# A change to a kernel

A Trainium2 kernel in Tile for eight cores. Each change is traced through the code before it is run; then its result is given, and at the end why.

## The kernel

This version passes the check below. Lines that stand in the diff are not repeated here, as marked.

~~~python
from concourse import mybir
import concourse.bass as bass
from concourse.masks import make_identity
F32 = mybir.dt.float32
BF = mybir.dt.bfloat16
U16 = mybir.dt.uint16
I32 = mybir.dt.int32
U32 = mybir.dt.uint32
ALU = mybir.AluOpType
ACT = mybir.ActivationFunctionType
AX = mybir.AxisListType
GROUP = [list(range(8))]
def input_shard_spec():
    eight = ("core_a", "core_b", "hbm")
    return {
        "x": (("core_a", "core_b"), "hbm", None),
        "ctx_768": (("core_a", "core_b"), None, None),
        "L0_ffn_w_gate": (eight, None),
        "L0_ffn_w_up": (eight, None),
        "L0_ffn_w_down": (eight, None),
    }
def kernel(tc, ins, outs):
    nc = tc.nc
    out = outs[0]
    x, ctx = ins["x"], ins["ctx_768"]
    Wq, Wk, Wv = ins["L0_xattn_Wq"], ins["L0_xattn_Wk"], ins["L0_xattn_Wv"]
    Wo, bo = ins["L0_xattn_Wo"], ins["L0_xattn_bo"]
    wg, wu, wd = ins["L0_ffn_w_gate"], ins["L0_ffn_w_up"], ins["L0_ffn_w_down"]
    T, MR = 4, 26
    E = mybir.EngineType
    dve, act = nc.vector.tensor_copy, nc.scalar.copy
    EPS = 1e-5
    def bcast(ap, n):
# ... lines 34 to 41 stand in the diff
        ctx_a = cp.tile([128, 192], BF, name="ctx_a")
        ctx_b = cp.tile([MR, 192], BF, name="ctx_b")
        wk_sb = cp.tile([96, 2, 1024], BF, name="wk_sb")
        wq_sb = cp.tile([128, 2, 1024], BF, name="wq_sb")
# ... lines 46 to 116 stand in the diff
        def make_ctxT():
            tp = pf.tile([128, 2, 256], BF, name="ff")
            for k in range(2):
                nc.tensor.transpose(tp[0:96, k, 0:128], ctx_a[:, k * 96:(k + 1) * 96], ident[:])
                nc.tensor.transpose(tp[0:96, k, 128:154], ctx_b[:, k * 96:(k + 1) * 96], ident[0:MR, 0:MR])
            nc.scalar.copy(ctxT[:], tp[0:96, :, 0:154])
# ... lines 123 to 202 stand in the diff
            for i in range(2):
                c = q2 * 2 + i
                for k in range(2):
                    nc.tensor.matmul(pq[:, i, :], lhsT=wq_sb[:, k, c * 128:(c + 1) * 128], rhs=xnT[:, k, n0:n0 + 256],
                                     start=(k == 0), stop=(k == 1))
            eng(qTs[hh][:, q2 * 2:q2 * 2 + 2, :], pq[:])
        def dots(hh, g):
            qT, etM = qTs[hh], etMs[hh]
            c = 2 * g
            pdd = [pd.tile([128, 2, 256], F32, name="dd") for _ in range(2)]
            for u in range(2):
                for i in range(2):
                    nc.tensor.matmul(pdd[i][:, u, :], lhsT=kT[64 * i:64 * (i + 1), c + u, :],
                                     rhs=qT[64 * i:64 * (i + 1), c + u, :], start=True, stop=True)
            for i in range(2):
                nc.scalar.activation(etM[:, 2 * c + i:2 * c + i + 3:2, :], pdd[i][:], ACT.Exp, scale=0.125)
        def dots_rem(hh, g2):
            pr = pd.tile([128, 2, 256], F32, name="dd")
            for gi in range(2):
                for i in range(2):
                    c = g2 * 4 + gi * 2 + i
                    nc.tensor.matmul(pr[64 * i:64 * (i + 1), gi, :], lhsT=kR[:, c, :], rhs=qTs[hh][:, c, :], start=True, stop=True)
            nc.scalar.activation(etRs[hh][:, g2 * 2:g2 * 2 + 2, :], pr[:], ACT.Exp, scale=0.125)
        def av(hh, g):
            pas = []
            for t in range(2):
                ts = slice(t * 128, (t + 1) * 128)
                pa = pqa.tile([128, 260], F32, name="qa")
                nc.tensor.matmul(pa[:], lhsT=etRs[hh][:, g, ts], rhs=vR[:, g].rearrange("p j d -> p (j d)"),
                                 start=True, stop=False, skip_group_check=True)
                for j in range(4):
                    h = 4 * g + j
# ... lines 235 to 267 stand in the diff
            yield
            nc.vector.tensor_tensor(n[:], n[:], m[:], op=ALU.add)
            yield
            nc.vector.tensor_tensor(n[:], n[:], m[:], op=ALU.subtract)
            yield
            nc.vector.tensor_tensor(v(dst), v(n[:]), bj(sb[:]), op=ALU.mult)
            yield
        w_all = cp.tile([128, 8, 544], BF, name="w_all")
        w_q = cp.tile([128, 704], BF, name="w_q")
        wb = wt[:].rearrange("p (b j) -> p b j", j=16)
        w_s = cp.tile([128, 44], F32, name="w_s")
        w_r = cp.tile([128, 44], F32, name="w_r")
        w_n = cp.tile([128, 704], F32, name="w_n")
        w_m = cp.tile([128, 704], F32, name="w_m")
        def wquant1():
            w_amax = cp.tile([128, 44], F32, name="w_amax")
            nc.vector.tensor_reduce(out=w_amax[:], in_=wb, axis=AX.X, op=ALU.max, apply_absolute_value=True)
            yield
            nc.vector.tensor_scalar(w_s[:], w_amax[:], 1.0 / 6.0, 1e-12, op0=ALU.mult, op1=ALU.max)
            yield
            nc.vector.reciprocal(w_r[:], w_s[:])
            yield
            nc.vector.tensor_scalar(w_r[:], w_r[:], 1.0 - 2.0 ** -22, None, op0=ALU.mult)
            nc.gpsimd.tensor_tensor(w_n[:].rearrange("p (b j) -> p b j", j=16), wb, bcast(w_r[:], 16), op=ALU.mult)
            yield
        def wquant2():
            nc.vector.tensor_scalar(w_m[:].bitcast(U32), w_n[:].bitcast(U32), 0x7F800000, None, op0=ALU.bitwise_and)
            yield
            nc.vector.tensor_scalar(w_m[:], w_m[:], 1.0, 1.5 * 2.0 ** 22, op0=ALU.max, op1=ALU.mult)
            nc.gpsimd.tensor_tensor(w_n[:], w_n[:], w_m[:], op=ALU.add)
            nc.gpsimd.tensor_tensor(w_n[:], w_n[:], w_m[:], op=ALU.subtract)
            yield
        def wquant3():
            nc.vector.tensor_tensor(
                w_q[0:88, 0:512].rearrange("p (w j b) -> p w b j", w=2, j=16),
                w_n[0:88, 0:512].rearrange("p (w b j) -> p w b j", w=2, j=16),
                bcast(w_s[0:88, 0:32].rearrange("p (w b) -> p w b", w=2), 16), op=ALU.mult)
            nc.vector.tensor_tensor(
                w_q[96:128, :].rearrange("p (j b) -> p b j", j=16),
                w_n[96:128, :].rearrange("p (b j) -> p b j", j=16),
                bcast(w_s[96:128, :], 16), op=ALU.mult)
        def wshare():
            tp = pf.tile([128, 544], BF, name="ff")
            for i in range(4):
                nc.tensor.transpose(tp[:, i * 88:(i + 1) * 88], w_q[0:88, i * 128:(i + 1) * 128], ident[0:88, 0:88])
            for i in range(6):
                w = 128 if i < 5 else 64
                nc.tensor.transpose(tp[0:w, 352 + i * 32:352 + (i + 1) * 32], w_q[96:128, i * 128:i * 128 + w],
                                    ident[96:128, 96:128])
            nc.vector.tensor_copy(w_mine[:, 0:512], tp[:, 0:512])
            nc.vector.tensor_copy(w_mine[0:64, 512:544], tp[0:64, 512:544])
# ... lines 319 to 412 stand in the diff
                for g in list(gens):
                    if next(g, gens) is gens:
                        gens.remove(g)
        def step(g, n=1):
# ... lines 417 to 506 stand in the diff
~~~

## The check

Each version is built for the chip and then run in the instruction-level simulator with its race detector on. The run must end, and the outputs must be finite and agree with the reference within bounds. A version can fail by a data race, a semaphore race, a deadlock, NaN or inf, wrong values, a read of memory that it has not written, or a refusal by the build. The simulator fills memory that was never written with NaN and refuses most reads of bytes that still belong to an earlier tile. Tile gives a tile its slot at its first write; tiles of one tag take their slots in the order in which the code first writes them, while other ready work may be reordered; a deadlock over slots is found when the kernel is built. The race detector takes semaphore waits and drains, with what follows from them, as order. Queue order serves between TensorE's matmuls and transposes, except in the row-tile case below; on another engine it does not order a compute instruction's write after an earlier compute instruction's read, whatever the distance. It also counts as data races, when nothing orders them, two engines on one PSUM bank and 32-partition quadrant, reads included; two matmuls from different row tiles of one tiling mode into one bank and quadrant; and two Pool instructions in which different Q7 cores both read or both write the same 16 partitions, the cores being counted from each operand's start partition. A wait on an engine's compute instruction covers its earlier compute instructions. Most reads of SBUF or PSUM bytes last written under another tensor's name are refused, padding included.

## Change 1, to the kernel above

~~~diff
--- before.py
+++ after.py
@@ -34,8 +34,9 @@
         return ap.unsqueeze(len(ap.shape)).broadcast_to(list(ap.shape) + [n])
     with tc.sbuf_pool(name="const", bufs=1) as cp, tc.sbuf_pool(name="work", bufs=2) as wp, \
             tc.tile_pool(name="pd", bufs=3, space=bass.MemoryType.PSUM) as pd, \
-            tc.tile_pool(name="pq", bufs=3, space=bass.MemoryType.PSUM) as pqa, \
+            tc.tile_pool(name="pq", bufs=2, space=bass.MemoryType.PSUM) as pqa, \
             tc.tile_pool(name="pf", bufs=2, space=bass.MemoryType.PSUM) as pf, \
+            tc.tile_pool(name="pw", bufs=1, space=bass.MemoryType.PSUM) as pw_, \
             nc.allow_low_precision("bf16 working precision"):
         x_sb = cp.tile([128, T, 256], BF, name="x_sb")
         xv = x[0].rearrange("(t p) c -> p t c", p=128)
@@ -46,71 +47,73 @@
         wv_sb = cp.tile([96, 2, 1024], BF, name="wv_sb")
         wo_sb = cp.tile([128, 8, 256], BF, name="wo_sb")
         wt = cp.tile([128, 704], BF, name="wt")
-        bo_sb = cp.tile([128, 256], BF, name="bo_sb")
+        bo_sb = cp.tile([1, 256], BF, name="bo_sb")
+        junk = cp.tile([128, 512], BF, name="junk")
+        nc.vector.memset(junk[:], 0.0)
+        nc.vector.memset(wt[64:128, :], 0.0)
+        nc.vector.memset(wt[0:64, 512:704], 0.0)
         nc.sync.dma_start(out=x_sb[:, 0:2], in_=xv[:, 0:2])
         nc.scalar.dma_start(out=ctx_a[:], in_=ctx[0, 0:128, :])
-        nc.gpsimd.dma_start(out=ctx_b[:], in_=ctx[0, 128:154, :])
+        nc.scalar.dma_start(out=ctx_b[:], in_=ctx[0, 128:154, :])
         nc.scalar.dma_start(out=wk_sb[:], in_=Wk.rearrange("(k p) d -> p k d", p=96))
         nc.sync.dma_start(out=wq_sb[:], in_=Wq.rearrange("(k p) d -> p k d", p=128))
         nc.sync.dma_start(out=x_sb[:, 2:4], in_=xv[:, 2:4])
-        nc.vector.memset(wt[64:128, :], 0.0)
-        nc.vector.memset(wt[0:64, 512:704], 0.0)
-        nc.gpsimd.dma_start(out=wt[0:88, 0:256], in_=wg[:, :])
-        nc.gpsimd.dma_start(out=wt[0:88, 256:512], in_=wu[:, :])
-        nc.gpsimd.dma_start(out=wt[96:128, :], in_=wd[:, :])
+        nc.sync.dma_start(out=wt[0:88, 0:256], in_=wg[:, :])
+        nc.sync.dma_start(out=wt[0:88, 256:512], in_=wu[:, :])
+        nc.sync.dma_start(out=wt[96:128, :], in_=wd[:, :])
         nc.sync.dma_start(out=wv_sb[:], in_=Wv.rearrange("(k p) d -> p k d", p=96))
         nc.sync.dma_start(out=wo_sb[:], in_=Wo.rearrange("(k p) d -> p k d", p=128))
-        nc.gpsimd.dma_start(out=bo_sb[:], in_=bo[:].unsqueeze(0).broadcast_to([128, 256]))
+        nc.sync.dma_start(out=bo_sb[:], in_=bo[:].unsqueeze(0))
         ident = cp.tile([128, 128], BF, name="ident")
+        make_identity(nc, ident[:])
         mhalf = cp.tile([128, 1], F32, name="mhalf")
-        junk = cp.tile([128, 512], BF, name="junk")
         kR = cp.tile([128, 8, 64], BF, name="kR")
         ctxR = cp.tile([96, 2, 4, 32], BF, name="ctxR")
         vM = cp.tile([128, 16, 65], BF, name="vM")
         vR = cp.tile([128, 4, 4, 65], BF, name="vR")
         w_mine = cp.tile([128, 544], BF, name="w_mine")
-        nc.vector.memset(junk[:], 0.0)
+        ones = cp.tile([128, 128], BF, name="ones")
         nc.vector.memset(mhalf[:], -0.5)
-        make_identity(nc, ident[:])
+        nc.vector.memset(kR[:], 0.0)
         nc.vector.memset(ctxR[:], 0.0)
-        nc.vector.memset(kR[:], 0.0)
-        nc.vector.memset(vR[:], 0.0)
+        nc.gpsimd.memset(w_mine[64:128, 512:544], 0.0)
+        nc.gpsimd.memset(vR[:], 0.0)
         nc.gpsimd.memset(vM[:, :, 64:65], 1.0)
         for j in range(4):
             nc.gpsimd.memset(vR[32 * j:32 * j + MR, :, j, 64:65], 1.0)
-        nc.vector.memset(w_mine[:], 0.0)
-        pj = pd.tile([128, 512], F32, name="dd")
-        for _ in range(7):
-            nc.tensor.matmul(pj[:], lhsT=junk[:, 0:128], rhs=junk[:], start=True, stop=True)
-        def rstd_of(mv, n, name):
-            ve = wp.tile([128, n], F32, name=name + "_ve")
+        nc.gpsimd.memset(ones[:], 1.0)
+        pj = pw_.tile([128, 512], F32, name="pj")
+        def warm(n):
+            for _ in range(n):
+                nc.tensor.matmul(pj[:], lhsT=junk[:, 0:128], rhs=junk[:], start=True, stop=True)
+        def rstd_of(mv, rs, n):
+            ve = wp.tile([128, n], F32, name=f"ve{n}")
             nc.vector.tensor_scalar(ve[:], mv[:, :, 1], EPS, None, op0=ALU.add)
-            rs = wp.tile([128, n], F32, name=name + "_rs")
             nc.gpsimd.tensor_tensor(rs[:], ve[:], mhalf[:].broadcast_to([128, n]), op=ALU.pow)
-            return rs
         xnT = cp.tile([128, 2, 512], BF, name="xnT")
         ln1 = {}
         def ln1_stats(hh):
             mv = cp.tile([128, 2, 2], F32, name=f"mv1{hh}")
             st = cp.tile([128, 2, 6], F32, name=f"st1{hh}")
+            rs = cp.tile([128, 2], F32, name=f"rs1{hh}")
             for u in range(2):
                 nc.vector.bn_stats(st[:, u, :], x_sb[:, hh * 2 + u, :])
             for u in range(2):
                 nc.vector.bn_aggr(mv[:, u, :], st[:, u, :])
-            ln1[hh] = (mv, rstd_of(mv, 2, "ln1"))
+            rstd_of(mv, rs, 2)
+            ln1[hh] = [mv, rs]
         def ln1_apply(hh):
             mv, rs = ln1[hh]
-            xns = []
             for u in range(2):
-                t = hh * 2 + u
                 xn = wp.tile([128, 256], BF, name="xn")
-                nc.vector.tensor_scalar(xn[:], x_sb[:, t, :], mv[:, u, 0:1], rs[:, u:u + 1],
+                nc.vector.tensor_scalar(xn[:], x_sb[:, hh * 2 + u, :], mv[:, u, 0:1], rs[:, u:u + 1],
                                         op0=ALU.subtract, op1=ALU.mult)
-                xns.append(xn)
+                ln1[hh].append(xn)
+        def ln1_tr(hh):
             tp = pf.tile([128, 2, 2, 128], BF, name="ff")
             for u in range(2):
                 for k in range(2):
-                    nc.tensor.transpose(tp[:, k, u, :], xns[u][:, k * 128:(k + 1) * 128], ident[:])
+                    nc.tensor.transpose(tp[:, k, u, :], ln1[hh][2 + u][:, k * 128:(k + 1) * 128], ident[:])
             nc.vector.tensor_copy(xnT[:, :, hh * 256:(hh + 1) * 256], tp[:].rearrange("p k u n -> p k (u n)"))
         ctxT = cp.tile([96, 2, 154], BF, name="ctxT")
         kT = cp.tile([128, 8, 128], BF, name="kT")
@@ -123,80 +126,34 @@
         def make_ctxR():
             for k in range(2):
                 nc.vector.tensor_copy(ctxR[:, k, :, 0:MR], ctxT[:, k, 128:154].unsqueeze(1).broadcast_to([96, 4, MR]))
-        def make_k():
-            for c0 in range(0, 8, 2):
-                pk = pf.tile([128, 2, 256], F32, name="ff")
-                for c in (c0, c0 + 1):
-                    for k in range(2):
-                        nc.tensor.matmul(pk[:, c - c0, 0:154], lhsT=wk_sb[:, k, c * 128:(c + 1) * 128], rhs=ctxT[:, k, :],
-                                         start=(k == 0), stop=(k == 1))
-                nc.scalar.copy(kT[:, c0:c0 + 2, :], pk[:, :, 0:128])
-                nc.scalar.copy(kR[0:64, c0:c0 + 2, 0:MR], pk[0:64, :, 128:154])
-                nc.scalar.copy(kR[64:128, c0:c0 + 2, 32:32 + MR], pk[64:128, :, 128:154])
+        def make_k(g, pool, tag):
+            c0 = 2 * g
+            pk = pool.tile([128, 2, 256], F32, name=tag)
+            for c in (c0, c0 + 1):
+                for k in range(2):
+                    nc.tensor.matmul(pk[:, c - c0, 0:154], lhsT=wk_sb[:, k, c * 128:(c + 1) * 128], rhs=ctxT[:, k, :],
+                                     start=(k == 0), stop=(k == 1))
+            nc.scalar.copy(kT[:, c0:c0 + 2, :], pk[:, :, 0:128])
+            nc.vector.tensor_copy(kR[0:64, c0:c0 + 2, 0:MR], pk[0:64, :, 128:154])
+            nc.vector.tensor_copy(kR[64:128, c0:c0 + 2, 32:32 + MR], pk[64:128, :, 128:154])
         def make_v(hf):
             pv = pf.tile([128, 512], F32, name="ff")
             for k in range(2):
                 nc.tensor.matmul(pv[:], lhsT=ctxT[:, k, 0:128], rhs=wv_sb[:, k, hf * 512:(hf + 1) * 512],
                                  start=(k == 0), stop=(k == 1))
             nc.vector.tensor_copy(vM[:, hf * 8:(hf + 1) * 8, 0:64], pv[:].rearrange("p (h d) -> p h d", d=64))
-            pv = pf.tile([128, 512], F32, name="ff")
+            pv2 = pf.tile([128, 512], F32, name="ff")
             for k in range(2):
-                nc.tensor.matmul(pv[:], lhsT=ctxR[:, k].rearrange("p a b -> p (a b)"),
+                nc.tensor.matmul(pv2[:], lhsT=ctxR[:, k].rearrange("p j m -> p (j m)"),
                                  rhs=wv_sb[:, k, hf * 512:(hf + 1) * 512], start=(k == 0), stop=(k == 1))
-            pv4 = pv[:].rearrange("p (g j d) -> p g j d", g=2, j=4)
+            pv4 = pv2[:].rearrange("p (g j d) -> p g j d", g=2, j=4)
             for j in range(4):
                 nc.vector.tensor_copy(vR[32 * j:32 * (j + 1), hf * 2:hf * 2 + 2, j, 0:64], pv4[32 * j:32 * (j + 1), :, j, :])
         attn = cp.tile([128, T, 1024], BF, name="attn")
         qTs = [cp.tile([128, 8, 256], BF, name=f"qT{i}") for i in range(2)]
         etMs = [cp.tile([128, 16, 256], BF, name=f"etM{i}") for i in range(2)]
         etRs = [cp.tile([128, 4, 256], BF, name=f"etR{i}") for i in range(2)]
-        rall = [cp.tile([128, 2, 4, 4], F32, name=f"rall{i}") for i in range(2)]
-        ones = cp.tile([128, 1], BF, name="ones")
-        nc.gpsimd.memset(ones[:], 1.0)
-        def guard(hh):
-            rv = rall[hh][:].rearrange("p t g j -> p (t g j)")
-            ok = wp.tile([128, 32], F32, name="ok")
-            ok2 = wp.tile([128, 32], BF, name="ok2")
-            ok3 = wp.tile([128, 32], F32, name="ok3")
-            nc.gpsimd.tensor_scalar(ok[:], rv, 1e-30, None, op0=ALU.is_gt)
-            nc.gpsimd.tensor_scalar(ok3[:], rv, 1e30, None, op0=ALU.is_lt)
-            nc.gpsimd.tensor_tensor(ok2[:], ok[:], ok3[:], op=ALU.mult)
-            pc = pf.tile([1, 32], F32, name="ff")
-            nc.tensor.matmul(pc[:], lhsT=ones[:], rhs=ok2[:], start=True, stop=True)
-            cnt = cp.tile([1, 1], I32, name=f"cnt{hh}")
-            nc.vector.tensor_reduce(out=cnt[:], in_=pc[:], axis=AX.X, op=ALU.add)
-            return nc.values_load(cnt[:], engines=[E.PE, E.Activation, E.DVE], min_val=0, max_val=4096)
-        def fallback(hh):
-            for t in range(2):
-                ts = slice(t * 128, (t + 1) * 128)
-                for g in range(4):
-                    er = wp.tile([128, 4, 32], BF, name="er")
-                    nc.vector.memset(er[:], 0.0)
-                    for j in range(4):
-                        h = 4 * g + j
-                        i, c = h % 2, h // 2
-                        hp = slice(64 * i, 64 * (i + 1))
-                        pdd = pd.tile([128, 160], F32, name="dd")
-                        nc.tensor.matmul(pdd[:, 0:128], lhsT=qTs[hh][hp, c, ts], rhs=kT[hp, c, :], start=True, stop=True)
-                        nc.tensor.matmul(pdd[:, 128:160], lhsT=qTs[hh][hp, c, ts], rhs=kR[hp, c, 32 * i:32 * i + 32],
-                                         start=True, stop=True)
-                        mx = wp.tile([128, 1], F32, name="mx")
-                        nc.vector.tensor_reduce(out=mx[:], in_=pdd[:, 0:128 + MR], axis=AX.X, op=ALU.max)
-                        nc.vector.tensor_scalar(mx[:], mx[:], -0.125, None, op0=ALU.mult)
-                        em = wp.tile([128, 128], BF, name="em")
-                        nc.scalar.activation(em[:], pdd[:, 0:128], ACT.Exp, scale=0.125, bias=mx[:])
-                        nc.scalar.activation(er[:, j, 0:MR], pdd[:, 128:128 + MR], ACT.Exp, scale=0.125, bias=mx[:])
-                        tp = pf.tile([128, 128], BF, name="ff")
-                        nc.tensor.transpose(tp[:], em[:], ident[:])
-                        nc.vector.tensor_copy(etMs[hh][:, h, ts], tp[:])
-                    tp = pf.tile([128, 128], BF, name="ff")
-                    nc.tensor.transpose(tp[:], er[:].rearrange("p j m -> p (j m)"), ident[:])
-                    nc.vector.tensor_copy(etRs[hh][:, g, ts], tp[:])
-            for g in range(4):
-                av(hh, g)
-        def check_half(hh):
-            with tc.If(guard(hh) < 4096):
-                fallback(hh)
+        rall = cp.tile([128, T, 4, 4], F32, name="rall")
         def q_proj(hh, q2, eng):
             n0 = hh * 256
             pq = pqa.tile([128, 2, 256], F32, name="qa")
@@ -235,33 +192,71 @@
                     nc.tensor.matmul(pa[:, j * 65:(j + 1) * 65], lhsT=etMs[hh][:, h, ts], rhs=vM[:, h, :], start=False,
                                      stop=(j == 3), skip_group_check=True)
                 pas.append(pa[:].rearrange("p (j d) -> p j d", j=4))
-            rrs = []
             for t in range(2):
-                rr = rall[hh][:, t, g, :]
-                nc.vector.reciprocal(rr, pas[t][:, :, 64])
-                rrs.append(rr)
+                nc.vector.reciprocal(rall[:, 2 * hh + t, g, :], pas[t][:, :, 64])
             for t in range(2):
                 nc.vector.tensor_tensor(attn[:, hh * 2 + t, g * 256:(g + 1) * 256].rearrange("p (j d) -> p j d", j=4),
-                                        pas[t][:, :, 0:64], bcast(rrs[t], 64), op=ALU.mult)
-        def quant(dst, src, B, nm):
-            amax = wp.tile([128, B], F32, name=nm + "am")
-            nc.vector.tensor_reduce(out=amax[:], in_=src.rearrange("p (j b) -> p b j", j=16), axis=AX.X, op=ALU.max,
+                                        pas[t][:, :, 0:64], bcast(rall[:, 2 * hh + t, g, :], 64), op=ALU.mult)
+        def guard():
+            rv = rall[:].rearrange("p t g j -> p (t g j)")
+            ok = [wp.tile([128, 64], F32, name=f"ok{i}") for i in range(2)]
+            ok2 = wp.tile([128, 64], BF, name="ok2")
+            nc.gpsimd.tensor_scalar(ok[0][:], rv, 1e-30, None, op0=ALU.is_gt)
+            nc.gpsimd.tensor_scalar(ok[1][:], rv, 1e30, None, op0=ALU.is_lt)
+            nc.gpsimd.tensor_tensor(ok2[:], ok[0][:], ok[1][:], op=ALU.mult)
+            pc = pf.tile([1, 64], F32, name="ff")
+            nc.tensor.matmul(pc[:], lhsT=ones[:, 0:1], rhs=ok2[:], start=True, stop=True)
+            cnt = cp.tile([1, 1], I32, name="cnt")
+            nc.vector.tensor_reduce(out=cnt[:], in_=pc[:], axis=AX.X, op=ALU.add)
+            return cnt
+        def fallback(hh):
+            for t in range(2):
+                ts = slice(t * 128, (t + 1) * 128)
+                for g in range(4):
+                    er = wp.tile([128, 4, 32], BF, name="er")
+                    nc.vector.memset(er[:], 0.0)
+                    for j in range(4):
+                        h = 4 * g + j
+                        i, c = h % 2, h // 2
+                        hp = slice(64 * i, 64 * (i + 1))
+                        pdd = pd.tile([128, 160], F32, name="dd")
+                        nc.tensor.matmul(pdd[:, 0:128], lhsT=qTs[hh][hp, c, ts], rhs=kT[hp, c, :], start=True, stop=True)
+                        nc.tensor.matmul(pdd[:, 128:160], lhsT=qTs[hh][hp, c, ts], rhs=kR[hp, c, 32 * i:32 * i + 32],
+                                         start=True, stop=True)
+                        mx = wp.tile([128, 1], F32, name="mx")
+                        nc.vector.tensor_reduce(out=mx[:], in_=pdd[:, 0:128 + MR], axis=AX.X, op=ALU.max)
+                        nc.vector.tensor_scalar(mx[:], mx[:], -0.125, None, op0=ALU.mult)
+                        em = wp.tile([128, 128], BF, name="em")
+                        nc.scalar.activation(em[:], pdd[:, 0:128], ACT.Exp, scale=0.125, bias=mx[:])
+                        nc.scalar.activation(er[:, j, 0:MR], pdd[:, 128:128 + MR], ACT.Exp, scale=0.125, bias=mx[:])
+                        tp = pf.tile([128, 128], BF, name="ff")
+                        nc.tensor.transpose(tp[:], em[:], ident[:])
+                        nc.vector.tensor_copy(etMs[hh][:, h, ts], tp[:])
+                    tp = pf.tile([128, 128], BF, name="ff")
+                    nc.tensor.transpose(tp[:], er[:].rearrange("p j m -> p (j m)"), ident[:])
+                    nc.vector.tensor_copy(etRs[hh][:, g, ts], tp[:])
+            for g in range(4):
+                av(hh, g)
+        def quant(dst, src, nt, B, nm):
+            W = nt * 16 * B
+            amax = wp.tile([128, nt, B], F32, name=nm + "am")
+            nc.vector.tensor_reduce(out=amax[:], in_=src.rearrange("p t (j b) -> p t b j", j=16), axis=AX.X, op=ALU.max,
                                     apply_absolute_value=True)
             yield
-            s = wp.tile([128, B], F32, name=nm + "s")
+            s = wp.tile([128, nt, B], F32, name=nm + "s")
             nc.vector.tensor_scalar(s[:], amax[:], 1.0 / 6.0, 1e-12, op0=ALU.mult, op1=ALU.max)
             yield
-            sb = wp.tile([128, B], BF, name=nm + "sb")
+            sb = wp.tile([128, nt, B], BF, name=nm + "sb")
             nc.gpsimd.tensor_copy(sb[:], s[:])
-            r = wp.tile([128, B], BF, name=nm + "r")
+            r = wp.tile([128, nt, B], BF, name=nm + "r")
             nc.vector.reciprocal(r[:], s[:])
             yield
-            v = lambda ap: ap.rearrange("p (j b) -> p j b", j=16)
-            bj = lambda ap: ap.unsqueeze(1).broadcast_to([128, 16, B])
-            n = wp.tile([128, 16 * B], BF, name=nm + "n")
+            v = lambda ap: ap.rearrange("p t (j b) -> p t j b", j=16)
+            bj = lambda ap: ap.unsqueeze(2).broadcast_to([128, nt, 16, B])
+            n = wp.tile([128, nt, 16 * B], BF, name=nm + "n")
             nc.vector.tensor_tensor(v(n[:]), v(src), bj(r[:]), op=ALU.mult)
             yield
-            m = wp.tile([128, 16 * B], BF, name=nm + "m")
+            m = wp.tile([128, nt, 16 * B], BF, name=nm + "m")
             nc.vector.tensor_scalar(m[:].bitcast(U16), n[:].bitcast(U16), 0x7F80, None, op0=ALU.bitwise_and)
             yield
             nc.vector.tensor_scalar(m[:], m[:], 1.0, 96.0, op0=ALU.max, op1=ALU.mult)
@@ -319,94 +314,99 @@
             with tc.collective(replica_groups=GROUP, shared_outs=[w_all[:]], sems=1) as cc:
                 cc.remote_dma_broadcast_einops(w_all[:], w_mine[:], remote_sem=cc.sems[0], repeat="R p f -> S p R f")
                 cc.wait_inc(cc.sems[0], 16, acquire=[w_all[:]])
-        xb = cp.tile([128, T, 256], F32, name="xb")
         x1s = cp.tile([128, T, 256], F32, name="x1s")
         o_mine = cp.tile([128, T, 256], BF, name="o_mine")
+        xn2s = cp.tile([128, T, 256], BF, name="xn2s")
+        xqs = cp.tile([128, T, 256], BF, name="xqs")
         xqTs = cp.tile([128, T, 2, 128], BF, name="xqTs")
-        def proj(t):
+        gu = [[cp.tile([128, 704], BF, name=f"gu{t}{w}") for w in range(2)] for t in range(T)]
+        hs = [cp.tile([128, 704], BF, name=f"hh{t}") for t in range(T)]
+        hqs = [cp.tile([128, 704], BF, name=f"hq{t}") for t in range(T)]
+        pos, aTs = {}, {}
+        def proj_tr(t, eng):
             tpa = pf.tile([128, 8, 128], BF, name="ff")
             for c in range(8):
                 nc.tensor.transpose(tpa[:, c, :], attn[:, t, c * 128:(c + 1) * 128], ident[:])
-            aT = wp.tile([128, 8, 128], BF, name="aT")
-            nc.scalar.copy(aT[:], tpa[:])
-            yield
-            po = pf.tile([128, 256], F32, name="ff")
+            aTs[t] = aT = wp.tile([128, 8, 128], BF, name="aT")
+            eng(aT[:], tpa[:])
+        def proj_mm(t):
+            if t % 2 == 0:
+                po2 = pd.tile([128, 2, 256], F32, name="dd")
+                pos[t], pos[t + 1] = po2[:, 0, :], po2[:, 1, :]
+            po = pos[t]
+            nc.tensor.matmul(po, lhsT=ident[:], rhs=x_sb[:, t, :], start=True, stop=False)
+            nc.tensor.matmul(po, lhsT=ones[0:1, :], rhs=bo_sb[:], start=False, stop=False)
             for c in range(8):
-                nc.tensor.matmul(po[:], lhsT=aT[:, c, :], rhs=wo_sb[:, c, :], start=(c == 0), stop=(c == 7))
-            nc.vector.tensor_tensor(x1s[:, t, :], po[:], xb[:, t, :], op=ALU.add)
-            yield
-        xqs = {}
-        def xchain(t):
-            x1 = x1s[:, t, :]
-            mv2 = wp.tile([128, 1, 2], F32, name="mv2")
-            st = wp.tile([128, 6], F32, name="bnst")
-            nc.vector.bn_stats(st[:], x1)
-            yield
-            nc.vector.bn_aggr(mv2[:, 0, :], st[:])
-            yield
-            rs2 = rstd_of(mv2, 1, "ln2")
-            yield
-            xn2 = wp.tile([128, 256], BF, name="xn2")
-            nc.vector.tensor_scalar(xn2[:].rearrange("p (j b) -> p b j", j=16), x1.rearrange("p (b j) -> p b j", j=16),
-                                    mv2[:, 0, 0:1], rs2[:], op0=ALU.subtract, op1=ALU.mult)
-            yield
-            xqs[t] = xq = wp.tile([128, 256], BF, name="xq")
-            yield from quant(xq[:], xn2[:], 16, "x")
-        def xq_tr(t):
-            tpx = pf.tile([128, 2, 128], BF, name="ff")
-            for k in range(2):
-                nc.tensor.transpose(tpx[:, k, :], xqs[t][:, k * 128:(k + 1) * 128], ident[:])
-            nc.scalar.copy(xqTs[:, t], tpx[:])
-        gu = {}
-        def gateup(t, pool=pf, tag="ff"):
+                nc.tensor.matmul(po, lhsT=aTs[t][:, c, :], rhs=wo_sb[:, c, :], start=False, stop=(c == 7))
+        def xchain(p):
+            ts = (2 * p, 2 * p + 1)
+            mv = wp.tile([128, 2, 2], F32, name="mv2")
+            rs = wp.tile([128, 2], F32, name="rs2")
+            nb = wp.tile([128, 2], F32, name="nb2")
+            for u, t in enumerate(ts):
+                st = wp.tile([128, 6], F32, name="st2")
+                nc.vector.bn_stats(st[:], pos[t])
+                nc.scalar.copy(x1s[:, t, :], pos[t])
+                yield
+                nc.vector.bn_aggr(mv[:, u, :], st[:])
+                yield
+            rstd_of(mv, rs, 2)
+            for u, t in enumerate(ts):
+                nc.gpsimd.tensor_scalar(nb[:, u:u + 1], mv[:, u, 0:1], rs[:, u:u + 1], -1.0, op0=ALU.mult, op1=ALU.mult)
+            for u, t in enumerate(ts):
+                nc.scalar.activation(xn2s[:, t, :].rearrange("p (j b) -> p b j", j=16),
+                                     pos[t].rearrange("p (b j) -> p b j", j=16), ACT.Identity,
+                                     scale=rs[:, u:u + 1], bias=nb[:, u:u + 1])
+            yield
+            yield from quant(xqs[:, 2 * p:2 * p + 2, :], xn2s[:, 2 * p:2 * p + 2, :], 2, 16, "x")
+        def xq_tr(p):
+            tpx = pf.tile([128, 2, 2, 128], BF, name="ff")
+            for u in range(2):
+                for k in range(2):
+                    nc.tensor.transpose(tpx[:, u, k, :], xqs[:, 2 * p + u, k * 128:(k + 1) * 128], ident[:])
+            nc.scalar.copy(xqTs[:, 2 * p:2 * p + 2], tpx[:])
+        def gateup(t, pool, tag):
             xqT = xqTs[:, t]
             perm = lambda ap: ap.rearrange("p (j f b) -> p f b j", j=16, f=2)
-            gu[t] = []
-            for w in range(2):
-                d = wp.tile([128, 704], BF, name="sgyy"[2 * w:2 * w + 2])
-                gu[t].append(d)
-                for f in range(2):
+            for f in range(2):
+                for w in range(2):
                     pg = pool.tile([128, 352], F32, name=tag)
                     for k in range(2):
                         col = (w * 2 + k) * 88
                         nc.tensor.matmul(pg[:].rearrange("p (r i) -> p r i", r=4), lhsT=xqT[:, k, :],
                                          rhs=w_all[:, f * 4:(f + 1) * 4, col:col + 88], start=(k == 0), stop=(k == 1))
-                    nc.scalar.activation(perm(d[:])[:, f], pg[:].rearrange("p (b j) -> p b j", j=16),
+                    nc.scalar.activation(perm(gu[t][w][:])[:, f], pg[:].rearrange("p (b j) -> p b j", j=16),
                                          ACT.Silu if w == 0 else ACT.Identity)
-        hqs = {}
+        def hmul(t, eng):
+            eng.tensor_tensor(hs[t][:], gu[t][0][:], gu[t][1][:], op=ALU.mult)
         def hchain(t):
-            h = wp.tile([128, 704], BF, name="h")
-            nc.vector.tensor_tensor(h[:], gu[t][0][:], gu[t][1][:], op=ALU.mult)
-            yield
-            hqs[t] = hq = wp.tile([128, 704], BF, name="hq")
-            yield from quant(hq[:], h[:], 44, "h")
+            yield from quant(hqs[t][:].unsqueeze(1), hs[t][:].unsqueeze(1), 1, 44, "h")
         hTs = {}
         def hq_tr(t):
-            hq = hqs[t]
             tph = pf.tile([128, 6, 128], BF, name="ff")
             for c in range(6):
                 w = 128 if c < 5 else 64
-                nc.tensor.transpose(tph[0:w, c, :], hq[:, c * 128:c * 128 + w], ident[:])
-            hT = wp.tile([128, 6, 128], BF, name="hT")
+                nc.tensor.transpose(tph[0:w, c, :], hqs[t][:, c * 128:c * 128 + w], ident[:])
+            hTs[t] = hT = wp.tile([128, 6, 128], BF, name="hT")
             nc.scalar.copy(hT[:, 0:5, :], tph[:, 0:5, :])
             nc.scalar.copy(hT[0:64, 5, :], tph[0:64, 5, :])
-            hTs[t] = hT
         def down(t):
-            pw = pf.tile([128, 256], F32, name="ff")
+            pw = pqa.tile([128, 256], F32, name="qa")
             for c in range(6):
                 w = 128 if c < 5 else 64
                 nc.tensor.matmul(pw[:].rearrange("p (r i) -> p r i", r=8), lhsT=hTs[t][0:w, c, :],
                                  rhs=w_all[0:w, :, 352 + c * 32:352 + (c + 1) * 32], start=(c == 0), stop=(c == 5))
             nc.vector.tensor_tensor(o_mine[:, t, :], pw[:], x1s[:, t, :], op=ALU.add)
-        o_all = [cp.tile([128, 8, 2, 256], BF, name=f"o_all{t}") for t in range(2)]
-        ov = out[:, :, :].flatten().rearrange("(r u t p c) -> u p r t c", r=8, u=2, t=2, p=128)
-        def send(hh):
-            with tc.collective(replica_groups=GROUP, shared_outs=[o_all[hh][:]], sems=1) as cc:
-                cc.remote_dma_broadcast_einops(o_all[hh][:], o_mine[:, 2 * hh:2 * hh + 2, :], remote_sem=cc.sems[0],
+        ov = out[:, :, :].flatten().rearrange("(r t p c) -> t p r c", r=8, t=T, p=128)
+        o_pc = {}
+        def send(t0, n):
+            o_pc[t0] = oa = cp.tile([128, 8, n, 256], BF, name=f"o_all{t0}")
+            with tc.collective(replica_groups=GROUP, shared_outs=[oa[:]], sems=1) as cc:
+                cc.remote_dma_broadcast_einops(oa[:], o_mine[:, t0:t0 + n, :], remote_sem=cc.sems[0],
                                                repeat="R p t f -> S p R t f")
-                cc.wait_inc(cc.sems[0], 16, acquire=[o_all[hh][:]])
-            nc.sync.dma_start(out=ov[hh][:, :, 0], in_=o_all[hh][:, :, 0])
-            nc.scalar.dma_start(out=ov[hh][:, :, 1], in_=o_all[hh][:, :, 1])
+                cc.wait_inc(cc.sems[0], 16, acquire=[oa[:]])
+            for i in range(n):
+                (nc.sync, nc.scalar)[i].dma_start(out=ov[t0 + i], in_=oa[:, :, i])
         def go(*gens):
             gens = list(gens)
             while gens:
@@ -417,90 +417,104 @@
             for _ in range(n):
                 next(g, None)
         with tc.manual_schedule(engines={E.PE, E.Activation, E.DVE}):
+            warm(8)
             ln1_stats(0)
             make_ctxT()
+            warm(2)
             ln1_stats(1)
-            make_k()
+            make_k(0, pqa, "qa")
             ln1_apply(0)
+            make_k(1, pqa, "qa")
+            ln1_tr(0)
+            make_k(2, pqa, "qa")
+            make_k(3, pqa, "qa")
             make_ctxR()
             q_proj(0, 0, dve)
-            q_proj(0, 1, act)
-            dots_rem(0, 0)
+            q_proj(0, 1, dve)
             dots(0, 0)
             q_proj(0, 2, dve)
+            dots(0, 1)
+            dots_rem(0, 0)
             q_proj(0, 3, dve)
-            w1 = wquant1()
-            go(w1)
-            dots(0, 1)
             ln1_apply(1)
+            dots(0, 2)
+            ln1_tr(1)
             make_v(0)
+            dots(0, 3)
+            go(wquant1())
             make_v(1)
-            nc.gpsimd.tensor_tensor(xb[:], x_sb[:], bo_sb[:].unsqueeze(1).broadcast_to([128, T, 256]), op=ALU.add)
+            dots_rem(0, 1)
             av(0, 0)
-            dots_rem(0, 1)
-            dots(0, 2)
             go(wquant2())
-            q_proj(1, 0, dve)
+            q_proj(1, 0, act)
+            q_proj(1, 1, act)
             av(0, 1)
-            dots(0, 3)
-            q_proj(1, 1, dve)
+            dots(1, 0)
             av(0, 2)
-            wquant3()
-            q_proj(1, 2, dve)
+            q_proj(1, 2, act)
+            dots(1, 1)
+            dots_rem(1, 0)
             av(0, 3)
             q_proj(1, 3, act)
+            wquant3()
+            proj_tr(0, dve)
             wshare()
-            check_half(0)
-            p0, p1 = proj(0), proj(1)
-            dots_rem(1, 0)
-            step(p0)
-            step(p1)
-            dots(1, 0)
-            step(p0)
-            step(p1)
-            x0, x1 = xchain(0), xchain(1)
-            for _ in range(3):
-                step(x0); step(x1)
-            dots(1, 1)
+            dots(1, 2)
+            proj_tr(1, dve)
+            dots(1, 3)
+            proj_mm(0)
+            dots_rem(1, 1)
+            proj_mm(1)
             av(1, 0)
-            for _ in range(3):
-                step(x0); step(x1)
-            dots_rem(1, 1)
-            dots(1, 2)
+            x01 = xchain(0)
+            step(x01, 3)
             av(1, 1)
-            for _ in range(3):
-                step(x0); step(x1)
-            dots(1, 3)
+            step(x01, 2)
             av(1, 2)
-            go(x0, x1)
+            step(x01, 2)
+            av(1, 3)
+            go(x01)
+            cnt = guard()
             xq_tr(0)
+            proj_tr(2, act)
+            gateup(0, pd, "dd")
+            proj_tr(3, act)
+            hmul(0, nc.gpsimd)
+            proj_mm(2)
+            gateup(1, pd, "dd")
+            proj_mm(3)
+            hmul(1, nc.gpsimd)
+            x23 = xchain(1)
+            h0, h1, h2, h3 = [hchain(t) for t in range(T)]
+            go(x23, h0)
+            with tc.If(nc.values_load(cnt[:], engines=[E.PE, E.Activation, E.DVE, E.Pool], min_val=0, max_val=8192) < 8192):
+                for hh in range(2):
+                    fallback(hh)
+                for p in range(2):
+                    for t in (2 * p, 2 * p + 1):
+                        proj_tr(t, act)
+                        proj_mm(t)
+                    go(xchain(p))
+                xq_tr(0)
+                for t in range(2):
+                    gateup(t, pd, "dd")
+                    hmul(t, nc.vector)
+                go(hchain(0))
             xq_tr(1)
-            av(1, 3)
-            gateup(0)
-            check_half(1)
-            p2, p3 = proj(2), proj(3)
-            step(p2)
-            gateup(1)
-            step(p3)
-            h0, h1 = hchain(0), hchain(1)
-            step(h0, 3)
-            step(p2)
-            step(p3)
-            x2, x3 = xchain(2), xchain(3)
-            go(h0, x2)
             hq_tr(0)
-            xq_tr(2)
-            go(h1, x3)
+            gateup(2, pd, "dd")
+            hmul(2, nc.gpsimd)
             down(0)
+            gateup(3, pd, "dd")
+            hmul(3, nc.gpsimd)
+            go(h1)
             hq_tr(1)
-            xq_tr(3)
-            gateup(2, pd, "dd")
-            gateup(3, pd, "dd")
             down(1)
-            send(0)
-            go(hchain(2), hchain(3))
+            send(0, 2)
+            go(h2, h3)
             hq_tr(2)
             hq_tr(3)
             down(2)
+            send(2, 1)
             down(3)
-            send(1)
+            send(3, 1)
~~~

### Trace

1. Hunks in order.
- Pools: `pq` goes from 3 to 2 banks and `pw` is added with 1.
- Loads: gpsimd DMAs move to sync and scalar; `bo_sb` becomes [1,256]; the `junk` and `wt` memsets move up.
- Memsets: `vR` moves from DVE to Pool; `w_mine` is memset only at [64:128, 512:544]; `ones` becomes [128,128].
- LN1 is split into apply and transpose. `make_k` uses tag "qa", with its `kR` copies on DVE.
- One `rall` and one `guard` replace the per-half pair. `quant` gains a dim `nt`.
- Projection: residual and bias go through PE into a shared "dd" tile. `xchain` handles pairs. `gu`, `hs`, `hqs` become constants.
- Sends become three. The schedule is rewritten with one `If`.

2. PSUM space. 3 + 2 + 2 + 1 = 8 banks. The largest tiles, `tpa` [128,8,128] BF and `po2` [128,2,256] F32, are each 2048 bytes, one bank. The space fits exactly.

3. Loads. `wt[64:128]` and `wt[0:64,512:704]` are zeroed by DVE before the three DMAs overwrite parts of them. Does moving the DMAs to HWDGE bring in a cast? The Trainium skill's DMA page ties casts to GpSimd. The passing code already loads x, ctx, Wq, Wk, Wv and Wo into BF tiles through sync or scalar, so those are not casts. The dtypes of wg, wu, wd and bo are not printed; nothing shown sets them apart.

4. `w_mine`. `wshare` copies `tp[:, 0:512]`: columns 0:352 are filled by four transposes with 128 output partitions, and 352:512 by i = 0..4 with w = 128. Column block 512:544 is written at 0:64 from i = 5, and at 64:128 by the Pool memset. Every byte that is broadcast has a writer.

5. `vR` on Pool. `nc.gpsimd.memset(vR[:], 0.0)` is followed by `nc.gpsimd.memset(vR[32 * j:32 * j + MR, :, j, 64:65], 1.0)`. Counted from the operand's start, for j = 1 core 0 writes partitions 32..47, while in the full memset core 2 writes them. For j = 0 the cores agree; for j = 2 and 3 they differ. These are same-byte writes by different cores, so queue order does not suffice. Is there a wait? The code writes none itself; both go through the tile `vR`, whose write-after-write dependency Tile tracks, and Tile generates the semaphores. The in-place chains of `quant` on DVE, such as `n` = `n` + `m`, already need waits within one engine under this detector, so same-engine dependencies do get them. A wait on the first memset's completion covers all eight cores. It closes on that tracking and remains the weakest point. The later DVE writes to `vR[..., 0:64]` cross engines and touch other columns than the ones.

6. LN1. `xn` has two slots: `ln1_apply(0)` fills both, `ln1_tr(0)` reads them, and `ln1_apply(1)` follows in schedule order. `rs1{hh}` is written by the Pool pow before the apply. `ident` comes from `make_identity`, traced before its first transpose.

7. `make_k`. Two "qa" slots serve g = 0..3. ACT reads `pk` into `kT` and DVE reads it into `kR`: two engines on one bank, but one tensor, so Tile serializes them. `kR` is zeroed before its partial writes. The consumers precede the next reuse in each engine's order, so no cycle forms.

8. Attention order. `dots(0,g)` uses c = 2g and 2g+1, produced by `q_proj(0,g)`; the calls appear as 0, 1, dots 0, 2, dots 1, rem 0, 3, dots 2, dots 3. `dots_rem(0,1)` precedes `av(0,0)`. For half 1, `dots(1,1)` follows `q_proj(1,1)`, `dots(1,3)` follows `q_proj(1,3)`, and `dots_rem(1,1)` precedes `av(1,0)`. `av` holds both "qa" slots until its DVE products; the next "qa" write waits only for those earlier DVE instructions.

9. Shared `po2`. `proj_mm(0)` opens columns 0:256 and ends with `stop=(c == 7)`; only afterwards does `proj_mm(1)` start at 256:512. The PSUM page says a start clears bits over the bank but keeps data, so the finished first half survives. The K=1 matmul `ones[0:1, :]` against `bo_sb` sits in the same group as K=128 ones. It is not a second row tile of one tiling mode, and queue order serves. `bn_stats` on DVE and `nc.scalar.copy` on ACT share the bank, serialized within one tensor.

10. Do the "dd" slots deadlock? `proj_mm(2)` takes one slot and keeps it until `xchain(1)`. `gateup(1)` then writes four "dd" tiles. The released slots come from a free pool: tiles one and two use the two remaining slots; the third takes the first one released after its ACT activation, and so does the fourth. `proj_mm(3)` follows and writes the held tile. Earlier, `po2` for 0/1 coexists only with the one tile of `dots_rem(1,1)`. No cycle.

11. `xchain`. nb = mean·rs·(-1), then Identity(rs·x + nb) = (x − mean)·rs, a per-partition scale and bias in SBUF. `quant` with nt = 2: `bj(r)` is [128,2,16,16], three free dims, as many as `wquant3` already gives `tensor_tensor`. For h, nt = 1 and B = 44 give 704 columns. `gu` is covered by f = 0, 1 with 22·16 each.

12. `guard` and `If`. The count is 64·128 = 8192, matching `< 8192`. `rall` has all 4·4·4 entries written once `av(1,3)` is done. Pool work inside the `If` (pow, `nb`, `sb`) is matched by `E.Pool` in `values_load`. The branch body rebuilds `x1s`, `xqs`, `xqTs[0:2]`, `gu`, `hs` and `hqs[0]`, all constants; the unstarted generators h1..h3 read constants afterwards. No stale tile crosses the boundary.

13. Tail. `hT` has two slots: 0 and 1 are released by `down(0)` and `down(1)` before 2 and 3. `hT[64:128,5]` is neither written nor read. `ov` is (r t p c) with T = 4 and `ov[t0+i]` is [128,8,256], equal to `oa[:, :, i]`. `send(2,1)` reads `o_mine[:,2:3]` while `down(3)` writes index 3, which is disjoint. Each send has its own semaphore and `oa`. The `o_all` bytes stay 8192 + 4096 + 4096.

14. Weighing. Shapes, slots, coverage and the accumulation groups all close. The riskiest new access is the Pool overwrite of `vR` across cores; the tracked write-after-write on tile `vR` closes it. Should that order be absent, a data race would be met first. The forecast is a pass.

Verdict before the run: it passes the check (chance of passing: 64 in 100).

### Result

The version passed the check.

## Why change 1 passed

A near version deadlocked:

~~~text
concourse.bass_interp.DeadlockException: Deadlock detected!
Tile ff_569 (needed by I-570, InstMatmult from kernel.py::307) is waiting for a slot of tag 'ff' (without tag= or offset=, a tile's tag is its name) of pool 'pf' (bufs=2); all of that tag's slots are held by ff_541, ff_558.
If the tiles on a line above must be live at the same time, raise bufs= for their tag or give some of them another tag.
Core 0, ins I-571, InstMatmult from kernel.py::307 deadlocked waiting for instruction I-570, InstMatmult from kernel.py::307 to start in instruction I-571
[cut]
~~~

From that version to this one:

~~~diff
--- before.py
+++ after.py
@@ -330,10 +330,13 @@
             aTs[t] = aT = wp.tile([128, 8, 128], BF, name="aT")
             eng(aT[:], tpa[:])
-        def proj_mm(t, pool=pf, tag="ff"):
-            pos[t] = po = pool.tile([128, 256], F32, name=tag)
-            nc.tensor.matmul(po[:], lhsT=ident[:], rhs=x_sb[:, t, :], start=True, stop=False)
-            nc.tensor.matmul(po[:], lhsT=ones[0:1, :], rhs=bo_sb[:], start=False, stop=False)
+        def proj_mm(t):
+            if t % 2 == 0:
+                po2 = pd.tile([128, 2, 256], F32, name="dd")
+                pos[t], pos[t + 1] = po2[:, 0, :], po2[:, 1, :]
+            po = pos[t]
+            nc.tensor.matmul(po, lhsT=ident[:], rhs=x_sb[:, t, :], start=True, stop=False)
+            nc.tensor.matmul(po, lhsT=ones[0:1, :], rhs=bo_sb[:], start=False, stop=False)
             for c in range(8):
-                nc.tensor.matmul(po[:], lhsT=aTs[t][:, c, :], rhs=wo_sb[:, c, :], start=False, stop=(c == 7))
+                nc.tensor.matmul(po, lhsT=aTs[t][:, c, :], rhs=wo_sb[:, c, :], start=False, stop=(c == 7))
         def xchain(p):
             ts = (2 * p, 2 * p + 1)
@@ -343,6 +346,6 @@
             for u, t in enumerate(ts):
                 st = wp.tile([128, 6], F32, name="st2")
-                nc.vector.bn_stats(st[:], pos[t][:])
-                nc.scalar.copy(x1s[:, t, :], pos[t][:])
+                nc.vector.bn_stats(st[:], pos[t])
+                nc.scalar.copy(x1s[:, t, :], pos[t])
                 yield
                 nc.vector.bn_aggr(mv[:, u, :], st[:])
@@ -353,5 +356,5 @@
             for u, t in enumerate(ts):
                 nc.scalar.activation(xn2s[:, t, :].rearrange("p (j b) -> p b j", j=16),
-                                     pos[t][:].rearrange("p (b j) -> p b j", j=16), ACT.Identity,
+                                     pos[t].rearrange("p (b j) -> p b j", j=16), ACT.Identity,
                                      scale=rs[:, u:u + 1], bias=nb[:, u:u + 1])
             yield
@@ -456,4 +459,5 @@
             wquant3()
             proj_tr(0, dve)
+            wshare()
             dots(1, 2)
             proj_tr(1, dve)
@@ -462,5 +466,4 @@
             dots_rem(1, 1)
             proj_mm(1)
-            wshare()
             av(1, 0)
             x01 = xchain(0)
~~~

The riskiest place is the projection sums. `po` for each tile of a pair must stay in PSUM until the Identity activation of `xchain`, its last reader.

In the near version `proj_mm` defaulted to `pool=pf, tag="ff"`, so `proj_mm(0)` and `proj_mm(1)` filled both slots. `wshare()` came next and asked for a third "ff" tile. The message fits: line 307 is the first transpose in `wshare`, I-570 needs ff_569, and ff_541 and ff_558 hold the slots. Their ids match too: 541 plus ten matmuls, the six entries of `dots_rem(1,1)` and the next tile gives 558; ten more matmuls and the tile of `wshare` give 569.

The slots could be freed only by `xchain(0)`, whose `bn_stats` stands behind the `w_mine` copies of `wshare` in the manual DVE order, and those copies wait for the transposes. That closes the cycle.

Here `po2 = pd.tile([128, 2, 256], F32, name="dd")` keeps the sums out of `pf`, and `wshare()` runs before `proj_mm(0)`. The code suggests that either edit alone breaks this cycle (not run). Sharing one bank stays sound by the PSUM page: the second `start=True` clears bits, not data, after the first group has ended.

The rule, from the message and the code: all slots of a tag held by tiles whose releases lie behind the waiter is a deadlock.

On a chip. No chip run of this version is shown, and a pass in the simulator leaves that open.

The trace in hindsight. The forecast was right. Steps 9 and 10 carried it: a finished half survives the second start, and the held "dd" slot leaves two for `gateup`.

Step 10 is false in "coexists only with the one tile of `dots_rem(1,1)`": the two `pdd` tiles of `dots(1,3)` can still hold the other slots when `po2` is first written. Their Exp reads stand earlier on ACT, so no cycle forms.

The trace counted "dd" but did not walk "ff" through `proj_tr`, `wshare` and `proj_mm`, where the near version broke; step 14's claim that slots close is unsupported there.

Step 3 rests on unprinted dtypes, and step 9's row-tile remark on a guess. The pass settles both for the checker, and step 5's order on `vR`.

To carry over. When a change makes a PSUM tile live longer under a manual schedule, walk that tile's tag through every later first write until its last reader, and check that at no waiter all slots of the tag are held by tiles whose releases depend on that waiter, through data, an engine's order or both.
